# A change to a kernel

A Trainium2 kernel in raw Bass. Each change is traced through the code before it is run; then its result is given, and at the end why.

## The inputs

From the reference program:

~~~python
kernel_name = 'mk_gnn_preln_d2_gnn_r64_813fa7'
~~~

The reference program's inputs, by name, type and shape:

~~~text
x: float32 [100000, 128]
src: int32 [50000]
dst: int32 [50000]
edge_attr_16: float32 [50000, 16]
L0_gnn_Ws: float32 [3, 128, 128]
L0_gnn_att_src: float32 [3, 128]
L0_gnn_att_dst: float32 [3, 128]
L0_gnn_bias: float32 [3, 128]
L1_gnn_enc_w0: float32 [16, 128]
L1_gnn_enc_b0: float32 [128]
L1_gnn_w1_0: float32 [128, 256]
L1_gnn_b1_0: float32 [256]
L1_gnn_g0: float32 [256]
L1_gnn_be0: float32 [256]
L1_gnn_rm0: float32 [256]
L1_gnn_rv0: float32 [256]
L1_gnn_w2_0: float32 [256, 128]
L1_gnn_b2_0: float32 [128]
L1_gnn_enc_w: float32 [2, 16, 128]
L1_gnn_enc_b: float32 [2, 128]
L1_gnn_w1: float32 [2, 256, 256]
L1_gnn_b1: float32 [2, 256]
L1_gnn_g: float32 [2, 256]
L1_gnn_be: float32 [2, 256]
L1_gnn_rm: float32 [2, 256]
L1_gnn_rv: float32 [2, 256]
L1_gnn_w2: float32 [2, 256, 128]
L1_gnn_b2: float32 [2, 128]
~~~

## The kernel

This version passes the check below. Parts that the changes do not touch are left out, as marked.

~~~python
from contextlib import ExitStack
import concourse.bass as bass
from concourse import mybir
ALU = mybir.AluOpType
ACT = mybir.ActivationFunctionType
F32 = mybir.dt.float32
I32 = mybir.dt.int32
BF16 = mybir.dt.bfloat16
P = 128
J = 4
TN = P * J
U = 8
M = 3
BIG = 1e30
EPS_LN = 1e-5
EPS_BN = 1e-5
EPS_SM = 1e-16
SLOPE = 0.2
C = 128
H = 256
DE = 16
EA = DE + 1
A_PARTS = (0, 0, 0, 1, 1, 2)
W_PARTS = (0, 1, 2, 0, 1, 0)
KA = EA * len(A_PARTS)
CP = 132
def gnn_program(nc, x, src, dst, attr, Ws, a_src, a_dst, gat_b, enc_w0, enc_b0, w1_0, b1_0, g_0, be_0, rm_0,
                rv_0, w2_0, b2_0, enc_w, enc_b, w1, b1, g, be, rm, rv, w2, b2, out):
    N = x.shape[0]
    E = src.shape[0]
    NT = -(-N // TN)
    NT += -NT % 4
    LAST = N - TN
    R = -(-E // (P * U))
    R += 1 - R % 2
    ET = R * U
    ETP = ET + 2 * U
    NB_ = 4
    EB = ET // NB_
    NR = (NT + 1) * TN
    TRASH = NR - P
    SKIP = 2 * N
    assert EB * NB_ == ET and EB <= P and R >= 7 and NT >= 16
    def dram(name, shape, dt=F32):
        return nc.dram_tensor(name, shape, dt, kind="Internal").ap()
    h0_d = dram("h0_d", (N, C))
# ... lines 47 to 50 left out
    AW = [C + EA, C, C]
    agg_d = [[dram(f"agg{m}{b}_d", (NR, AW[m])) for b in range(2)] for m in range(M)]
    eaT_d = dram("eaT_d", (NT, KA, TN), BF16)
    msg_d = dram("msg_d", (R * P, U * C))
    x2_rows = xx2_d.rearrange("n (t c) -> (n t) c", t=2)
# ... lines 56 to 59 left out
    with ExitStack() as ctx:
        def sb(name, shape, dt=F32):
            return ctx.enter_context(nc.sbuf_tensor(name, shape, dt))
        def sem(name):
            return ctx.enter_context(nc.semaphore(name))
        def sems(name, n):
            return [sem(f"{name}{k}") for k in range(n)]
        ps = [ctx.enter_context(nc.psum_tensor(f"ps{k}", [P, 512], F32)) for k in range(8)]
        ident = sb("ident", [P, P])
        last_row = sb("last_row", [P, P])
        later = sb("later", [P, P])
        ones_row = sb("ones_row", [1, P])
        zeros = sb("zeros", [P, J * (C + EA)])
        mhalf = sb("mhalf", [P, U])
        trash_id = sb("trash_id", [P, 1])
        self_ea = sb("self_ea", [P, J, EA])
        W = sb("W", [P, M, C])
# ... lines 77 to 79 left out
        ENC = sb("ENC", [EA, M, C])
        ENCT = sb("ENCT", [P, M, EA])
        EP = sb("EP", [EA, M, H])
        EPP = sb("EPP", [EA, 3, M, H], BF16)
        EPS = sb("EPS", [KA, M, H], BF16)
        BN = sb("BN", [P, 5, M, 2])
        BNS = sb("BNS", [P, M, 2])
        BNT = sb("BNT", [P, M, 2])
        B2 = sb("B2", [P, M, C])
        GBC = sb("GBC", [P, M])
        GBR = sb("GBR", [1, M, C])
        AR = sb("AR", [P, 2, M, C])
        VC = sb("VC", [P, 2 * M])
        VR = sb("VR", [P, 2 * M, C])
        rowI = sb("rowI", [EB, 3, NB_, P], I32)
        keys = sb("keys", [P, 3, ET])
        META = sb("META", [P, 4, ET])
        cnt = sb("cnt", [P, ET])
        tmp = sb("tmp", [P, 2, ET])
        IDX = sb("IDX", [P, 7, ETP], I32)
        NEED = sb("NEED", [1, R], I32)
# ... lines 101 to 105 left out
        s_v = sem("s_v")
        s_gate = sem("s_gate")
        s_need = sem("s_need")
        n_idx = [0]
# ... lines 110 to 130 left out
        NW = len(weight_loads)
        block = ctx.enter_context(nc.Block())
        aX = sb("aX", [P, 4, J, C])
        aH = sb("aH", [P, 2, J, C])
        aT = sb("aT", [P, 2, 4, TN])
        aS = sb("aS", [P, 2, TN])
        aO = sb("aO", [P, 2, 2, J, C])
        aYG = sb("aYG", [P, 4, J, 2 * C])
# ... lines 139 to 152 left out
        NA = NT // 2
        def a_rounds(engine, a_pair, end):
            for p in range(3):
                a_pair(p, p % 2, p // 2, p == 0, False)
            with engine.Fori(1, end // 2) as i:
                a_pair(2 * i + 1, 1, i, False, False)
                a_pair(2 * i + 2, 0, i + 1, False, False)
            for p in range(2 * (end // 2) + 1, NA):
                a_pair(p, p % 2, p // 2, False, p == NA - 1)
# ... lines 162 to 196 left out
        RS = [(R + 1) // 2, R // 2]
        b_sc = [sems(f"b_sc{s}", U) for s in range(2)]
        b_names = ["b_fm", "b_gi", "b_d", "b_ne", "b_q", "b_e", "b_eu", "b_pr", "b_bn", "b_arg", "b_wx", "b_sw",
                   "b_acc", "b_tl", "b_bc", "b_cb", "b_tot", "b_rl", "b_a", "b_at", "b_atc", "b_h",
                   "b_th", "b_out", "b_oi", "b_mv", "b_ve", "b_rs", "b_nr", "b_xp"]
        (b_fm, b_gi, b_d, b_ne, b_q, b_e, b_eu, b_pr, b_bn, b_arg, b_wx, b_sw, b_acc, b_tl, b_bc, b_cb,
         b_tot, b_rl, b_a, b_at, b_atc, b_h, b_th, b_out, b_oi, b_mv, b_ve, b_rs, b_nr, b_xp) = [sem(n) for n in b_names]
        s_zero = sem("s_zero")
        s_eps = sem("s_eps")
        b_v = sem("b_v")
# ... lines 207 to 214 left out
        dK = sb("dK", [P, U])
        dGI = sb("dGI", [P, U], I32)
        dOI = sb("dOI", [P, U], I32)
        d_g = b_g[0]
        d_g0 = 32 * M * RS[0]
        d_a = sems("d_a", 2)
        d_at, d_k, d_gi, d_oi, d_t, d_s, d_acc, d_o = [
            sem(n) for n in ["d_at", "d_k", "d_gi", "d_oi", "d_t", "d_s", "d_acc", "d_o"]]
        fX = bXs
        fGI = sb("fGI", [P, 2, U], I32)
        fOI = sb("fOI", [P, 2, U], I32)
        f_gi = sem("f_gi")
        f_oi = sem("f_oi")
        f_g = sems("f_g", 2)
        f_st = sems("f_st", 2)
        f_ld = sems("f_ld", 2)
        def message_rows(r):
            return msg_d[bass.ds(r * P, P), :].rearrange("p (u c) -> p u c", u=U)
        def message_slot(s):
            return bO[:, :, s * C:(s + 1) * C]
        eG = aX[:, 0:2, :, :]
        eY = aX[:, 2:4, :, :]
        eA = bXd_flat[:, 0:4 * J * (C + EA)].rearrange("p (k b j c) -> p k b j c", k=2, b=2, j=J)
        eS = aO[:, 0, :, :, :]
        eE = sb("eE", [P, 2, J, KA])
        eQ = sb("eQ", [P, 2, 2 * J, EA])
        eB = sb("eB", [P, 2, 2 * J, EA], BF16)
        eHT = aS
        eET = sb("eET", [KA, 2, TN], BF16)
        eZ = aT[:, 0, :, :].rearrange("p (k h) n -> p k h n", k=2)
        eO = aH
        e_in = sems("e_in", 2)
        e_et = sems("e_et", 2)
        e_st = sems("e_st", 2)
        e_se = sems("e_se", 2)
        e_yi = sems("e_yi", 2)
        e_q = sem("e_q")
        e_s, e_tp, e_tc, e_z, e_zr, e_y, e_o, e_v = [
            sem(n) for n in ["e_s", "e_tp", "e_tc", "e_z", "e_zr", "e_y", "e_o", "e_v"]]
        def node_tile(t, buf):
            return buf[bass.ds(t * TN, TN), :].rearrange("(p j) c -> p j c", j=J)
        def last_tile(buf):
            return buf[LAST:N, :].rearrange("(p j) c -> p j c", j=J)
        def b_rounds(engine, b_round):
            for i in range(3):
                b_round(i, i % 2, i // 2)
            with engine.Fori(1, R // 2 - 1) as i:
                b_round(2 * i + 1, 1, i)
                b_round(2 * i + 2, 0, i + 1)
            b_round(R - 2, 1, R // 2 - 1)
            b_round(R - 1, 0, R // 2)
        @block.sync
        def _(sp):
            sp.wait_ge(s_pool, 1)
            full = E // P
            for k, (vec, off) in enumerate(((src, 0), (dst, 0), (dst, 1))):
                for b in range(NB_):
                    lo = b * EB
                    n = max(0, min(EB, (E - off) // P - lo))
                    if n:
                        sp.dma_start(rowI[0:n, k, b, :], vec[off + lo * P:off + (lo + n) * P]
                                     .rearrange("(t p) -> t p", p=P)).then_inc(s_idx, 16)
                        n_idx[0] += 1
                    rest = E - off - (lo + n) * P
                    if 0 <= n < EB and 0 < rest < P:
                        sp.dma_start(rowI[n:n + 1, k, b, 0:rest],
                                     vec[off + (lo + n) * P:E].rearrange("(t p) -> t p", t=1)).then_inc(s_idx, 16)
                        n_idx[0] += 1
            def tile_of(t):
                if isinstance(t, int) and (t + 1) * TN > N:
                    return last_tile
                return lambda buf: node_tile(t, buf)
            def stores_before(s, p, k):
                if isinstance(p, int) and 2 * p + k >= N // TN:
                    for kk in range(2):
                        sp.wait_ge(s[kk], 16 * (p + 1 + (kk < k)))
            def h0_out(p):
                for k in range(2):
                    stores_before(a_sh, p, k)
                    sp.wait_ge(a_h, 2 * J * p + J * (k + 1))
                    sp.dma_start(tile_of(2 * p + k)(h0_d), aH[:, k, :, :]).then_inc(a_sh[k], 16)
            def set_stores_before(s, p, q, k):
                if isinstance(p, int) and 2 * p + k >= N // TN:
                    for st in range(2):
                        for kk in range(2):
                            before = (p + 1 - st) // 2 + (st == q and kk < k)
                            sp.wait_ge(s[2 * st + kk], 16 * (before + 1))
            def yg_out(p, q):
                for k in range(2):
                    set_stores_before(a_sy, p, q, k)
                    sp.wait_ge(a_g, 2 * J * p + J * (k + 1))
                    sp.dma_start(tile_of(2 * p + k)(yg_d), aYG[:, 2 * q + k, :, :]).then_inc(a_sy[2 * q + k], 16)
            def a_pair(p, q, n, first, last):
                if not first and not last:
                    for k in range(2):
                        sp.wait_ge(a_y, 2 * (p - 1) + k + 1)
                        sp.wait_ge(a_xc[2 * (1 - q) + k], 16 * (n + q + 1))
                        sp.dma_start(aX[:, 2 * (1 - q) + k, :, :], tile_of(2 * p + 2 + k)(x)).then_inc(a_x[2 * (1 - q) + k], 16)
                for k in range(2):
                    sp.wait_ge(a_x[2 * q + k], 16 * (n + 1))
                    set_stores_before(a_xc, p, q, k)
                    sp.dma_start(tile_of(2 * p + k)(xx2_d[:, 0:C]), aX[:, 2 * q + k, :, :]).then_inc(a_xc[2 * q + k], 16)
                for m, (o, s) in enumerate(((x1_d, a_s1), (xx2_d[:, C:2 * C], a_s2))):
                    for k in range(2):
                        stores_before(s, p, k)
                        sp.wait_ge(a_o, 4 * p + 2 * m + k + 1)
                        sp.dma_start(tile_of(2 * p + k)(o), aO[:, k, m, :, :]).then_inc(s[k], 16)
                    if m == 0 and not (isinstance(p, int) and p < 2):
                        yg_out(p - 2, q)
                if not last:
                    h0_out(p + 1)
            for t in range(4):
                sp.dma_start(aX[:, t, :, :], node_tile(t, x)).then_inc(a_x[t], 16)
            sp.wait_ge(s_setup, 1)
            for g, q in enumerate(W_PARTS):
                sp.dma_start(EPS[g * EA:(g + 1) * EA, :, :], EPP[:, q, :, :]).then_inc(s_eps, 16)
            h0_out(0)
            a_rounds(sp, a_pair, NA - 4)
            yg_out(NA - 2, 0)
            yg_out(NA - 1, 1)
            for m in range(M):
                for b in range(2):
                    agg = agg_d[m][b]
                    n = J * AW[m]
                    sp.wait_ge(b_fm, m * R + 1)
                    with sp.Fori(0, NT + 1) as i:
                        sp.dma_start(agg[bass.ds(i * TN, TN), :].rearrange("(p j) c -> p (j c)", j=J),
                                     zeros[:, 0:n]).then_inc(s_zero, 16)
            def attrs(r, t0):
                for u in range(U):
                    left = E - (t0 + u) * P
                    if left > 0:
                        k = min(P, left)
                        sp.dma_start(dG[0:k, u, C:C + DE], attr[(t0 + u) * P:(t0 + u) * P + k, :]).then_inc(d_at, 16)
                    else:
                        sp.sem_inc(d_at, 16)
            def attr_round(r):
                sp.dma_start(dG[:, :, C:C + DE],
                             attr[bass.ds(r * (U * P), U * P), :].rearrange("(u p) c -> p u c", p=P)
                             ).then_inc(d_at, 16 * U)
            sp.wait_ge(s_dclr, 1)
            attr_round(0)
            with sp.Fori(1, R - 1) as i:
                sp.wait_ge(d_acc, U * i)
                attr_round(i)
            sp.wait_ge(d_acc, U * (R - 1))
            sp.wait_ge(d_at, 16 * U * (R - 1))
            attrs(R - 1, (R - 1) * U)
            for m in range(M):
                n0 = m * NT
                into = [g1_d, g2_d, out][m]
                def load_rows(k, t, m=m):
                    pick = tile_of(t)
                    own = pick(yg_d)[:, :, C:2 * C] if m == 0 else pick([None, g1_d, g2_d][m])
                    sp.dma_start(eG[:, k, :, :], own).then_inc(e_in[k], 16)
                    for b in range(2):
                        sp.dma_start(eA[:, k, b, :, 0:AW[m]], pick(agg_d[m][b])).then_inc(e_in[k], 16)
                def load_ea(k, t):
                    sp.dma_start(eET[:, k, :], eaT_d[bass.ds(t, 1), :, :].rearrange("o r n -> (o r) n")
                                 ).then_inc(e_et[k], 16)
                def load_y(k, t):
                    sp.dma_start(eY[:, k, :, :], tile_of(t)(yg_d)[:, :, 0:C]).then_inc(e_yi[k], 16)
                def e_out(p, more, m=m, n0=n0, into=into):
                    for k in range(2):
                        if isinstance(p, int) and 2 * p + k >= N // TN:
                            for kk in range(2):
                                sp.wait_ge(e_st[kk], 16 * (m * NA + p + 1 + (kk < k)))
                        sp.wait_ge(e_o, n0 + 2 * p + k + 1)
                        sp.dma_start(tile_of(2 * p + k)(into), eO[:, k, :, :]).then_inc(e_st[k], 16)
                        if more and m == M - 1:
                            load_y(k, 2 * p + 2 + k)
                def e_pair(p, first, more, m=m, n0=n0):
                    if more:
                        for k in range(2):
                            sp.wait_ge(e_s, n0 + 2 * p + k + 1)
                            load_rows(k, 2 * p + 2 + k)
                    if m == 0:
                        for k in range(2):
                            sp.wait_ge(e_tc, 4 * p + 2 * (k + 1))
                            sp.dma_start(eaT_d[bass.ds(2 * p + k, 1), :, :].rearrange("o r n -> (o r) n"),
                                         eET[:, k, :]).then_inc(e_se[k], 16)
                    if not first:
                        e_out(p - 1, True)
                    if more and m:
                        for k in range(2):
                            sp.wait_ge(e_z, 2 * (n0 + 2 * p + k + 1))
                            load_ea(k, 2 * p + 2 + k)
                if m:
                    def message_load(i, s, n, m=m):
                        sp.wait_ge(f_st[s], 16 * ((m - 1) * RS[s] + n + 1))
                        if not isinstance(i, int) or i > 1:
                            sp.wait_ge(d_acc, U * (m * R + i - 1))
                        sp.dma_start(message_slot(s), message_rows(i)).then_inc(f_ld[s], 16)
                    b_rounds(sp, message_load)
                for b in range(2):
                    sp.wait_ge(d_a[b], 16 * (U // 2) * R * (m + 1))
                if m == 0:
                    sp.wait_ge(s_zero, 16 * 2 * M * (NT + 1))
                else:
                    for k in range(2):
                        sp.wait_ge(e_st[k], 16 * (NA * m + 1))
                        sp.wait_ge(e_se[k], 16 * (NA + 1))
                for k in range(2):
                    load_rows(k, k)
                    if m:
                        load_ea(k, k)
                    if m == M - 1:
                        load_y(k, k)
                e_pair(0, True, True)
                with sp.Fori(1, NA - 3) as i:
                    e_pair(i, False, True)
                for p in range(NA - 3, NA):
                    e_pair(p, False, p < NA - 1)
                e_out(NA - 1, False)
            for k in range(2):
                sp.wait_ge(e_st[k], 16 * (NA * M + 1))
        @block.gpsimd
        def _(pool):
            pool.memset(rowI[:, 0:2, :, :], -1)
            pool.memset(rowI[:, 2, :, :], -2)
            pool.memset(ident[:, :], 0.0)
            pool.memset(last_row[:, :], 0.0)
            pool.memset(later[:, :], 1.0)
            pool.memset(ones_row[:, :], 1.0)
            pool.memset(zeros[:, :], 0.0)
            pool.memset(mhalf[:, :], -0.5)
            pool.memset(self_ea[:, :, :], 0.0)
            pool.memset(bXs[:, :, :, C:CP], 1.0)
            pool.memset(bXd[:, :, :, 2 * C:C + CP], 1.0)
            pool.memset(bCB[:, :, :], 0.0)
            pool.memset(bNC[:, :], 0.0)
            pool.memset(IDX[:, :, :], 0).then_inc(s_pool, 1)
            for s in a_sh + a_s1 + a_s2 + a_xc + a_sy + e_se + e_st:
                pool.sem_inc(s, 16)
            pool.wait_ge(s_pool, 1)
            pool.memset(self_ea[:, :, 0:1], 1.0)
            pool.memset(self_ea[:, :, DE:EA], 1.0)
            pool.affine_select(out=ident[:, :], in_=ident[:, :], compare_op=ALU.not_equal, fill=1.0, base=0,
                               pattern=[[-1, P]], channel_multiplier=1)
            pool.affine_select(out=last_row[:, :], in_=last_row[:, :], compare_op=ALU.not_equal, fill=1.0,
                               base=-(P - 1), pattern=[[0, P]], channel_multiplier=1)
            pool.affine_select(out=later[:, :], in_=later[:, :], compare_op=ALU.is_gt, fill=0.0, base=0,
                               pattern=[[1, P]], channel_multiplier=-1)
            pool.iota(trash_id[:, :], pattern=[[0, 1]], base=TRASH, channel_multiplier=1,
                      allow_small_or_imprecise_dtypes=True).then_inc(s_pool, 1)
            pool.wait_ge(s_w, 16 * NW)
            pool.tensor_scalar(BNS[:, :, :], BN[:, 3, :, :], EPS_BN, None, ALU.add).then_inc(s_pool, 1)
            pool.wait_ge(s_pool, 3)
            pool.tensor_tensor(BNT[:, :, :], BNS[:, :, :], mhalf[:, 0:2 * M].rearrange("p (m h) -> p m h", h=2),
                               ALU.pow).then_inc(s_pool, 1)
            def a_rstd(n, k, w):
                pool.wait_ge(a_mv, n)
                pool.sem_inc(s_gate, 1)
                pool.tensor_scalar(aVE[:, k, w, :], aMV[:, k, w, :, 1], EPS_LN, None, ALU.add).then_inc(a_pv, 1)
                pool.wait_ge(a_pv, n)
                pool.tensor_tensor(aRS[:, k, w, :], aVE[:, k, w, :], mhalf[:, 0:J], ALU.pow).then_inc(a_rs, 1)
            def a_pair(p, q, n, first, last):
                c = 2 if first else 4 * p
                if not last:
                    for k in range(2):
                        a_rstd(c + k + 1, k, 0)
                if not first:
                    for k in range(2):
                        a_rstd(c + 2 * (not last) + k + 1, k, 2 - q)
            for k in range(2):
                a_rstd(k + 1, k, 0)
            a_rounds(pool, a_pair, NA - 2)
            for k in range(2):
                a_rstd(4 * (NA - 1) + 2 + k + 1, k, 2)
            n_last = pool.to_reg(N - 1)
            lim2 = pool.to_reg(2 * N - 1)
            for s in a_sh + a_s1 + a_s2:
                pool.wait_ge(s, 16 * (NA + 1))
            for s in a_xc + a_sy:
                pool.wait_ge(s, 16 * (NA // 2 + 1))
            for m in range(M):
                r0 = m * R
                def b_rows(to, of, index, limit, signal):
                    pool.indirect_dma_start(to, None, of, bass.IndirectOffsetOnAxis(ap=index, axis=0),
                                            bounds_check=limit, oob_is_err=False).then_inc(signal, 16)
                def b_gather(i, s, m=m):
                    if not isinstance(i, int) or i > 1:
                        pool.wait_ge(b_rl, 2 * (m * R + i - 2) + 2)
                        if m < M - 1:
                            pool.wait_ge(b_xp, m * R + i - 1)
                    pool.wait_ge(b_gi, m * (R + 2) + i + 1)
                    pool.sem_inc(s_gate, 1)
                    two = m == M - 1
                    for u in range(U):
                        b_rows(bXs[:, s, u, 0:C], gat_src[m], bGI[:, s, two, u:u + 1], lim2 if two else n_last, b_g[s][u])
                        b_rows(bXd[:, s, u, (0 if two else C):2 * C], gat_dst[m], bGI[:, s, 1 - two, u:u + 1], n_last,
                               b_g[s][u])
                def b_deviations(i):
                    pool.wait_ge(b_mv, U * (i + 1) + i + 1)
                    pool.sem_inc(s_gate, 1)
                    pool.tensor_scalar(bRS[:, 0, :], bMV[:, :, 1], EPS_LN, None, ALU.add).then_inc(b_ve, 1)
                    pool.wait_ge(b_ve, i + 1)
                    pool.tensor_tensor(bRS[:, 1, :], bRS[:, 0, :], mhalf[:, 0:U], ALU.pow).then_inc(b_rs, 1)
                    pool.wait_ge(b_rs, i + 1)
                    pool.tensor_tensor(bNR[:, :], bRS[:, 1, :], bNG[:, :], ALU.mult).then_inc(b_nr, 1)
                def b_scatter(i, s, m=m):
                    r = m * R + i
                    pool.wait_ge(b_oi, r + 1)
                    for u in range(U):
                        pool.wait_ge(b_out, U * r + u + 1)
                        pool.sem_inc(s_gate, 1)
                        wid = 2 * C if m == M - 1 else C
                        pool.indirect_dma_start(gat_out[m], bass.IndirectOffsetOnAxis(ap=bOI[:, s, u:u + 1], axis=0),
                                                bOs[s][:, u, 0:wid], None, bounds_check=lim2 if m == 1 else n_last,
                                                oob_is_err=False).then_inc(b_sc[s][u], 16)
                def b_step(i, s, m=m):
                    if m == M - 1:
                        b_deviations(i)
                    if not isinstance(i, int) or i < R - 2:
                        b_gather(i + 2, s)
                    b_scatter(i, s)
                b_gather(0, 0)
                b_gather(1, 1)
                b_rounds(pool, lambda i, s, n: b_step(i, s))
                for s in range(2):
                    for u in range(U):
                        pool.wait_ge(b_sc[s][u], 16 * (m + 1) * RS[s])
            agg_last = pool.to_reg(NR - 1)
            pool.wait_ge(s_need, 1)
            pool.wait_ge(s_zero, 16 * 2 * M * (NT + 1))
            def add_rows(m, u, index):
                pool.indirect_dma_start(agg_d[m][u % 2], bass.IndirectOffsetOnAxis(ap=index, axis=0),
                                        dO[:, u, 0:AW[m]], None, bounds_check=agg_last,
                                        oob_is_err=True, compute_op=ALU.add).then_inc(d_a[u % 2], 16)
            def d_gather(r, u):
                if not isinstance(r, int) or r > 0:
                    pool.wait_ge(d_acc, U * (r - 1) + u + 1)
                pool.wait_ge(d_gi, r + 1)
                pool.sem_inc(s_gate, 1)
                pool.indirect_dma_start(dG[:, u, 0:C], None, gin_in[0],
                                        bass.IndirectOffsetOnAxis(ap=dGI[:, u:u + 1], axis=0),
                                        bounds_check=lim2, oob_is_err=False).then_inc(d_g[u], 16)
            def d_add(r, u):
                pool.wait_ge(d_oi, r + 1)
                pool.wait_ge(d_o, U * r + u + 1)
                if not isinstance(r, int) or U * r + u >= 2:
                    pool.wait_ge(d_a[u % 2], 16 * ((U // 2) * r + u // 2))
                pool.sem_inc(s_gate, 1)
                add_rows(0, u, dOI[:, u:u + 1])
            LAG = 3
            def d_step(r):
                for u in range(U + LAG):
                    if u < U:
                        d_gather(r, u)
                    if u >= LAG:
                        d_add(r - 1, u - LAG)
            for u in range(U):
                d_gather(0, u)
            d_step(1)
            with pool.Fori(2, R) as i:
                d_step(i)
            for u in range(U):
                d_add(R - 1, u)
            for m in range(1, M):
                f0 = [(m - 1) * RS[s] for s in range(2)]
                def messages_out(i, s, n, f0=f0):
                    pool.wait_ge(f_g[s], 16 * U * (f0[s] + n + 1))
                    pool.sem_inc(s_gate, 1)
                    pool.dma_start(message_rows(i), fX[:, s, :, 0:C]).then_inc(f_st[s], 16)
                def messages_in(i, s, n, m=m, f0=f0):
                    if not isinstance(i, int) or i > 1 or m > 1:
                        pool.wait_ge(f_st[s], 16 * (f0[s] + n))
                    pool.sem_inc(s_gate, 1)
                    pool.tensor_copy(fGI[:, s, :], IDX[:, 1, bass.ds(i * U, U)]).then_inc(f_gi, 1)
                    rows_of = pool.value_load(NEED[0:1, bass.ds(i, 1)], min_val=0, max_val=16 * NA)
                    for k in range(2):
                        pool.wait_ge(e_st[k], rows_of + 16 * ((m - 1) * NA + 2))
                    pool.wait_ge(f_gi, (m - 1) * R + i + 1)
                    pool.sem_inc(s_gate, 1)
                    for u in range(U):
                        pool.indirect_dma_start(fX[:, s, u, 0:C], None, gin_in[m],
                                                bass.IndirectOffsetOnAxis(ap=fGI[:, s, u:u + 1], axis=0),
                                                bounds_check=n_last, oob_is_err=False).then_inc(f_g[s], 16)
                    if not isinstance(i, int) or i > 0:
                        messages_out(i - 1, 1 - s, n - 1 + s)
                b_rounds(pool, messages_in)
                messages_out(R - 1, 0, R // 2)
                def f_add(i, s, n, m=m):
                    r = m * R + i
                    for b in range(2):
                        if m > 1 or not isinstance(i, int) or i > 1:
                            pool.wait_ge(d_a[b], 16 * (U // 2) * (r - 1))
                    pool.sem_inc(s_gate, 1)
                    pool.tensor_copy(fOI[:, s, :], IDX[:, 6, bass.ds(i * U, U)]).then_inc(f_oi, 1)
                    pool.wait_ge(f_oi, (m - 1) * R + i + 1)
                    for u in range(U):
                        pool.wait_ge(d_o, U * r + u + 1)
                        pool.wait_ge(d_a[u % 2], 16 * ((U // 2) * r + u // 2))
                        pool.sem_inc(s_gate, 1)
                        add_rows(m, u, fOI[:, s, u:u + 1])
                b_rounds(pool, f_add)
        @block.scalar
        def _(act):
            with nc.allow_non_contiguous_dma(reason="a few short vectors as columns"):
                for to, of in weight_loads:
                    act.dma_start(to, of).then_inc(s_w, 16)
            act.wait_ge(s_setup, 1)
            def normed(p, q, c):
                for k in range(2):
                    act.wait_ge(a_nm, c + k + 1)
                    act.wait_ge(a_sh[k], 16 * (p + 1))
                    for j in range(J):
                        act.activation(aH[:, k, j, :], aX[:, 2 * q + k, j, :], ACT.Relu, bias=aNM[:, k, 0, j:j + 1],
                                       scale=aRS[:, k, 0, j:j + 1]).then_inc(a_h, 1)
            def by_channel(p):
                for k in range(2):
                    act.wait_ge(a_tp, 2 * p + k + 1)
                    act.copy(aT[:, k, 0, :], ps[k][:, :]).then_inc(a_tc, 1)
            def normed_y(q, c, k):
                act.wait_ge(a_nm, c + k + 1)
                yg = aYG[:, 2 * q + k, :, :]
                for j in range(J):
                    act.activation(yg[:, j, C:2 * C], yg[:, j, 0:C], ACT.Relu,
                                   bias=aNM[:, k, 1 + q, j:j + 1], scale=aRS[:, k, 1 + q, j:j + 1]).then_inc(a_g, 1)
            def a_pair(p, q, n, first, last):
                c = 2 if first else 4 * p
                for m in range(M):
                    for k in range(2):
                        act.wait_ge(a_mm, 2 * M * p + 2 * m + k + 1)
                        act.activation(aS[:, k, :], ps[2 + k][:, :], ACT.Sigmoid,
                                       bias=GBC[:, m:m + 1]).then_inc(a_sg, 1)
                        if m:
                            act.wait_ge(a_bk, 2 * M * p + 2 * (m - 1) + k + 1)
                            act.wait_ge([a_s1, a_s2][m - 1][k], 16 * (p + 1))
                            act.copy(aO[:, k, m - 1, :, :], ps[4 + k][:, :].rearrange("p (j c) -> p j c", j=J)
                                     ).then_inc(a_o, 1)
                    if m < 2 and not (isinstance(p, int) and p < 2):
                        normed_y(q, 4 * p - 2, m)
                if not last:
                    normed(p + 1, 1 - q, c)
                    by_channel(p + 1)
            normed(0, 0, 0)
            by_channel(0)
            a_rounds(act, a_pair, NA - 2)
            for k in range(4):
                normed_y(k // 2, 4 * (NA - 1) + 2 * (k // 2), k % 2)
            for m in range(M):
                def b_round(i, s, n, m=m):
                    r = m * R + i
                    act.wait_ge(b_arg, r + 1)
                    act.activation(bW4[:, :, :], bARG[:, :, :], ACT.Exp).then_inc(b_wx, 1)
                    for h in range(2):
                        ins = act.activation(bXP[:, 4 * h:4 * h + 4, :], bXd[:, s, 4 * h:4 * h + 4, C:2 * C], ACT.Copy,
                                             bias=0.5)
                    ins.then_inc(b_xp, 1)
                    for h in range(2):
                        act.wait_ge(b_rl, 2 * r + h + 1)
                        for u in range(4 * h, 4 * h + 4):
                            act.activation(bA[:, u, :], bTOT[:, u, 0:C], ACT.Copy,
                                           scale=bRL[:, 1, u:u + 1]).then_inc(b_a, 1)
                        act.wait_ge(b_at, 2 * r + h + 1)
                        act.copy(bAT[:, 4 * h:4 * h + 4, :], ps[h][:, :].rearrange("p (u c) -> p u c", u=4)
                                 ).then_inc(b_atc, 1)
                    for h in range(2):
                        act.wait_ge(b_h, 2 * r + h + 1)
                        act.activation(bTH[:, 4 * h:4 * h + 4, :], ps[6 - 2 * h][:, :].rearrange("p (u c) -> p u c", u=4),
                                       ACT.Tanh, scale=0.5).then_inc(b_th, 1)
                    if m == M - 1:
                        act.wait_ge(b_nr, i + 1)
                        for u in range(U):
                            act.activation(bOs[s][:, u, C:2 * C], bOs[s][:, u, 0:C], ACT.Relu, bias=bNR[:, u:u + 1],
                                           scale=bRS[:, 1, u:u + 1]).then_inc(b_out, 1)
                b_rounds(act, b_round)
            for m in range(M):
                def d_round(r, m=m):
                    for u in range(U):
                        act.wait_ge(d_acc, U * r + u + 1)
                        if not isinstance(r, int) or r > 0:
                            act.wait_ge(d_a[u % 2], 16 * ((U // 2) * (r - 1) + u // 2 + 1))
                        act.copy(dO[:, u, 0:AW[m]], ps[2 + u % 4][:, 0:AW[m]]).then_inc(d_o, 1)
                if m == 0:
                    d_round(0)
                with act.Fori(1 if m == 0 else 0, R) as i:
                    d_round(m * R + i)
                n0 = m * NT
                def turned(p, m=m, n0=n0):
                    for k in range(2):
                        act.wait_ge(e_tp, n0 + 2 * p + k + 1)
                        if m == 0:
                            act.wait_ge(e_se[k], 16 * (p + 1))
                            act.copy(eET[:, k, :], ps[6 + k][0:KA, :]).then_inc(e_tc, 1)
                        act.copy(eHT[:, k, :], ps[k][:, :]).then_inc(e_tc, 1)
                def e_pair(p, more, m=m, n0=n0):
                    for k in range(2):
                        for h in range(2):
                            act.wait_ge(e_z, 2 * (n0 + 2 * p + k) + h + 1)
                            act.activation(eZ[:, k, h, :], ps[2 + 2 * k + h][:, :], ACT.Relu,
                                           bias=BNT[:, m, h:h + 1], scale=BNS[:, m, h:h + 1]).then_inc(e_zr, 1)
                    if more:
                        turned(p + 1)
                    if m < M - 1:
                        for k in range(2):
                            act.wait_ge(e_v, n0 + 2 * p + k + 1)
                            act.activation(eO[:, k, :, :], eO[:, k, :, :], ACT.Relu).then_inc(e_o, 1)
                turned(0)
                with act.Fori(0, NA - 1) as i:
                    e_pair(i, True)
                e_pair(NA - 1, False)
        @block.tensor
        def _(pe):
            def cols(b, u):
                return ps[b][:, u * P:(u + 1) * P]
# ... lines 722 to 745 left out
            def a_turn(p):
                for k in range(2):
                    pe.wait_ge(a_h, J * (2 * p + k + 1))
                    for j in range(J):
                        mm = pe.transpose(ps[k][:, j * P:(j + 1) * P], aH[:, k, j, :], ident[:, :])
                    mm.then_inc(a_tp, 1)
            def a_mul(p, m, k):
                if m == 0:
                    pe.wait_ge(a_tc, 2 * p + k + 1)
                else:
                    pe.wait_ge(a_xT, 2 * M * p + 2 * (m - 1) + k + 1)
                pe.matmul(ps[2 + k][:, :], W[:, m, :], aT[:, k, m, :], start=True, stop=True).then_inc(a_mm, 1)
            def a_back(p, m, k):
                pe.wait_ge(a_xT, 2 * M * p + 2 * m + k + 1)
                if m:
                    pe.wait_ge(a_o, 4 * p + 2 * (m - 1) + k + 1)
                for j in range(J):
                    mm = pe.transpose(ps[4 + k][:, j * P:(j + 1) * P], aT[:, k, m + 1, j * P:(j + 1) * P], ident[:, :])
                mm.then_inc(a_bk, 1)
            def a_pair(p, q, n, first, last):
                for k in range(2):
                    a_mul(p, 0, k)
                for m in range(M):
                    for k in range(2):
                        if m < M - 1:
                            a_mul(p, m + 1, k)
                        a_back(p, m, k)
                if not last:
                    a_turn(p + 1)
# ... lines 775 to 777 left out
            def b_keys(r):
                pe.wait_ge(b_fm, r + 1)
                for u in range(U):
                    pe.transpose(cols(2 + u // 4, u % 4), bFM[:, 0, u:u + 1].to_broadcast([P, P]), ident[:, :]
                                 ).then_inc(b_d, 1)
# ... lines 783 to 791 left out
                    def spread(u):
                        pe.wait_ge(b_tl, U * r + u + 1)
                        if u >= 3:
                            pe.wait_ge(b_cb, U * r + u - 2)
                        pe.matmul(bc_bank[u % 3][:, 0:C + 1], last_row[:, :], bTL[:, u, 0:C + 1],
                                  start=True, stop=True).then_inc(b_bc, 1)
# ... lines 798 to 825 left out
            for m in range(M):
                def keys_out(r):
                    pe.wait_ge(d_k, r + 1)
                    for u in range(U):
                        pe.transpose(cols(u // 4, u % 4), dK[:, u:u + 1].to_broadcast([P, P]), ident[:, :]
                                     ).then_inc(d_t, 1)
                def d_round(i):
                    keys_out(i)
                    for u in range(U):
                        pe.wait_ge(d_g[u], d_g0 + 16 * (i + 1))
                        if u == 0:
                            pe.wait_ge(d_at, 16 * U * (i + 1))
                        pe.wait_ge(d_s, U * i + u + 1)
                        if not isinstance(i, int) or U * i + u >= 4:
                            pe.wait_ge(d_o, U * i + u - 3)
                        pe.matmul(ps[2 + u % 4][:, 0:AW[0]], dS[:, u, :], dG[:, u, 0:AW[0]], start=True, stop=True
                                  ).then_inc(d_acc, 1)
                def f_round(i, s, n, m=m):
                    r = m * R + i
                    keys_out(r)
                    pe.wait_ge(f_ld[s], 16 * ((m - 1) * RS[s] + n + 1))
                    for u in range(U):
                        pe.wait_ge(d_s, U * r + u + 1)
                        pe.wait_ge(d_o, U * r + u - 3)
                        pe.matmul(ps[2 + u % 4][:, 0:C], dS[:, u, :], message_slot(s)[:, u, :], start=True, stop=True
                                  ).then_inc(d_acc, 1)
                if m == 0:
                    d_round(0)
                    with pe.Fori(1, R) as i:
                        d_round(i)
                else:
                    b_rounds(pe, f_round)
                n0 = m * NT
                tc = 2 if m == 0 else 1
                tc0 = 0 if m == 0 else NT
                def turn(p, m=m, n0=n0):
                    for k in range(2):
                        pe.wait_ge(e_s, n0 + 2 * p + k + 1)
                        if m == 0:
                            for j in range(J):
                                pe.transpose(ps[6 + k][0:KA, j * P:(j + 1) * P], eE[:, k, j, :], ident[:, :])
                        for j in range(J):
                            mm = pe.transpose(ps[k][:, j * P:(j + 1) * P], eS[:, k, j, :], ident[:, :])
                        mm.then_inc(e_tp, 1)
# ... lines 870 to 893 left out
                pe.wait_ge(s_eps, 16 * len(W_PARTS))
                with pe.Fori(0, NA - 1) as i:
                    e_pair(i, 1)
                e_pair(NA - 1, 0)
        @block.vector
        def _(v):
            done = [0]
            def link(ins):
                done[0] += 1
                ins.then_inc(s_v, 1)
                v.wait_ge(s_v, done[0])
# ... lines 905 to 932 left out
            link(v.tensor_scalar(NEED[:, :], NEED[:, :], 10, 4, ALU.arith_shift_right, ALU.logical_shift_left))
            v.sem_inc(s_need, 1)
            link(v.tensor_tensor(META[:, 1, 1:ET], keys[:, 1, 1:ET], ps[3][:, 0:ET - 1], ALU.not_equal))
            v.tensor_scalar(META[:, 2, :], META[:, 1, :], BIG, None, ALU.mult).then_inc(s_meta, 1)
# ... lines 937 to 958 left out
            for q in range(3):
                link(v.tensor_copy(EPP[:, q, :, :], EP[:, :, :]))
                if q < 2:
                    link(v.tensor_tensor(EP[:, :, :], EP[:, :, :], EPP[:, q, :, :], ALU.subtract))
            v.sem_inc(s_setup, 1)
            def stats(buf, k, w, slot):
                for j in range(J):
                    ins = v.bn_stats(aBS[:, k, w, j, :], buf[:, slot, j, 0:C])
                return ins
            def aggr(k, w):
                for j in range(J):
                    ins = v.bn_aggr(aMV[:, k, w, j, :], aBS[:, k, w, j, :])
                ins.then_inc(a_mv, 1)
            def shift(k, w, n):
                v.wait_ge(a_rs, n)
                v.scalar_tensor_tensor(out=aNM[:, k, w, :], in0=aMV[:, k, w, :, 0], scalar=-1.0, in1=aRS[:, k, w, :],
                                       op0=ALU.mult, op1=ALU.mult).then_inc(a_nm, 1)
            def a_stats(buf, w, q, c, loads=None):
                for k in range(2):
                    if loads is not None:
                        v.wait_ge(a_x[2 * q + k], 16 * (loads + 1))
                    ins = stats(buf, k, w, 2 * q + k)
                ins.then_inc(a_bs, 1)
                v.wait_ge(a_bs, c + 1)
                v.sem_inc(s_gate, 1)
                for k in range(2):
                    aggr(k, w)
            def add(p, m, k):
                v.wait_ge(a_sg, 2 * M * p + 2 * m + k + 1)
                if m:
                    v.wait_ge(a_xT, 2 * M * p + 2 * (m - 1) + k + 1)
                else:
                    v.wait_ge(a_tc, 2 * p + k + 1)
                v.tensor_tensor(aT[:, k, m + 1, :], aT[:, k, m, :], aS[:, k, :], ALU.add).then_inc(a_xT, 1)
# ... lines 993 to 1024 left out
            def steps(s, base, per):
                n = [0]
                def step(ins, wait=True):
                    n[0] += 1
                    ins.then_inc(s, 1)
                    if wait:
                        v.wait_ge(s, base + n[0])
                    return n[0] == per
                return step
            for m in range(M):
                vs, vd = VR[:, 2 * m, :], VR[:, 2 * m + 1, :]
                indices = IDX[:, 1:3, :] if m == M - 1 else IDX[:, 0:2, :]
                def b_begin(i, s, n, m=m, vs=vs, vd=vd, indices=indices):
                    v.tensor_copy(bNC[:, 0:1], bNC[:, U:U + 1])
                    v.tensor_copy(bFM[:, :, :], META[:, :, bass.ds(i * U, U)]).then_inc(b_fm, 1)
                    for u in range(U):
                        v.wait_ge(b_g[s][u], 32 * (m * RS[s] + n + 1))
                        v.tensor_tensor_reduce(bTL[:, u, 0:C], bXs[:, s, u, 0:C], vs, 1.0, 0.0, ALU.mult, ALU.add,
                                               bDT[:, 0, u:u + 1])
                        v.tensor_tensor_reduce(dO[:, u, 0:C], bXd[:, s, u, C:2 * C], vd, 1.0, 0.0, ALU.mult, ALU.add,
                                               bDT[:, 1, u:u + 1])
                        v.tensor_tensor_reduce(bSW[:, u, :], bXd[:, s, u, C:2 * C], vs, 1.0, 0.0, ALU.mult, ALU.add,
                                               bDT[:, 2, u:u + 1])
                    v.tensor_copy(bGI[:, s, :, :], indices[:, :, bass.ds(i * U + 2 * U, U)]).then_inc(b_gi, 1)
                def b_differ(r):
                    for u in range(U):
                        if u % 4 == 0:
                            v.wait_ge(b_d, U * r + u + 4)
                        v.tensor_scalar(bNE[:, u, :], ps[2 + u // 4][:, (u % 4) * P:(u % 4 + 1) * P], bFM[:, 0, u:u + 1], BIG,
                                        ALU.not_equal, ALU.mult).then_inc(b_ne, 1)
                def b_round(i, s, n, m=m, vs=vs, vd=vd):
# ... lines 1056 to 1064 left out
                    for u in range(U):
                        if u % 4 == 0:
                            v.wait_ge(b_e, U * r + u + 4)
                            v.sem_inc(s_gate, 1)
                        v.tensor_tensor_reduce(bTL[:, u, 0:P], bNE[:, u, :], ps[u // 4][:, (u % 4) * P:(u % 4 + 1) * P], 1.0,
                                               BIG, ALU.add, ALU.min, bNM[:, u:u + 1]).then_inc(b_eu, 1)
# ... lines 1071 to 1083 left out
                    def within(u):
                        v.wait_ge(b_acc, U * r + u + 1)
                        v.scalar_tensor_tensor(out=bTL[:, u, 0:C + 1], in0=bXd[:, s, u, C:2 * C + 1], scalar=bWS[:, u:u + 1],
                                               in1=ps[4 + u % 3][:, 0:C + 1], op0=ALU.mult, op1=ALU.add).then_inc(b_tl, 1)
                    def join(u):
                        v.wait_ge(b_bc, U * r + u + 1)
                        v.wait_ge(b_cb, U * r + u)
                        v.scalar_tensor_tensor(out=bTOT[:, u, 0:C + 1], in0=bCB[:, u, 0:C + 1], scalar=bW4[:, 2, u:u + 1],
                                               in1=bTL[:, u, 0:C + 1], op0=ALU.mult, op1=ALU.add).then_inc(b_tot, 1)
                        v.scalar_tensor_tensor(out=bCB[:, (u + 1) % U, 0:C + 1], in0=bCB[:, u, 0:C + 1],
                                               scalar=bW4[:, 3, u:u + 1], in1=[ps[7], ps[2], ps[3]][u % 3][:, 0:C + 1],
                                               op0=ALU.mult, op1=ALU.add).then_inc(b_cb, 1)
                        if u % 4 == 3:
                            v.wait_ge(b_tot, U * r + u + 1)
                            step(v.tensor_scalar(bRL[:, 0, u - 3:u + 1], bTOT[:, u - 3:u + 1, C], EPS_SM, None, ALU.add))
                            v.reciprocal(bRL[:, 1, u - 3:u + 1], bRL[:, 0, u - 3:u + 1]).then_inc(b_rl, 1)
# ... lines 1100 to 1109 left out
                    if not isinstance(n, int) or m * RS[s] + n > 0:
                        for u in range(U):
                            v.wait_ge(b_sc[s][u], 16 * (m * RS[s] + n))
                    v.sem_inc(s_gate, 1)
                    v.tensor_copy(bOI[:, s, :], IDX[:, 5 if m == 1 else 4, bass.ds(i * U, U)]).then_inc(b_oi, 1)
                    for h in range(2):
                        v.wait_ge(b_th, 2 * r + h + 1)
# ... lines 1117 to 1124 left out
                    else:
# ... lines 1126 to 1129 left out
                        step(ins)
                        v.sem_inc(s_gate, 1)
                        for u in range(U):
                            v.bn_aggr(bMV[:, u, :], bBS[:, u, :]).then_inc(b_mv, 1)
# ... lines 1134 to 1139 left out
                b_begin(0, 0, 0)
                v.wait_ge(b_fm, m * R + 1)
                b_differ(m * R)
                b_rounds(v, b_round)
# ... lines 1144 to 1148 left out
            link(v.memset(dG[:, :, C:C + DE], 0.0))
            v.sem_inc(s_dclr, 1)
            for m in range(M):
                if m == 0:
                    v.tensor_copy(dGI[:, :], IDX[:, 3, 0:U]).then_inc(d_gi, 1)
                def d_round(i, m=m):
                    r = m * R + i
                    v.tensor_copy(dK[:, :], keys[:, 0, bass.ds(i * U, U)]).then_inc(d_k, 1)
                    v.wait_ge(d_k, r + 1)
                    for u in range(U):
# ... lines 1159 to 1162 left out
                    if m == 0:
# ... lines 1164 to 1174 left out
                        v.wait_ge(d_c, 4 * i + 4)
                        v.tensor_scalar(IDX[:, 6, bass.ds(i * U, U)], bPR[:, :], trash_id[:, 0:1], None, ALU.add
                                        ).then_inc(d_ix, 1)
                        v.wait_ge(d_ix, i + 1)
                    v.wait_ge(d_s, U * (r + 1))
                    if m == 0:
                        for u in range(U):
                            v.wait_ge(d_g[u], d_g0 + 16 * (r + 1))
                        v.sem_inc(s_gate, 1)
                        v.tensor_copy(dGI[:, :], IDX[:, 3, bass.ds(i * U + U, U)]).then_inc(d_gi, 1)
                        if not isinstance(r, int) or r > 0:
                            for b in range(2):
                                v.wait_ge(d_a[b], 16 * (U // 2) * r)
                        v.sem_inc(s_gate, 1)
                        v.tensor_copy(dOI[:, :], IDX[:, 6, bass.ds(i * U, U)]).then_inc(d_oi, 1)
                if m == 0:
                    d_round(0)
                with v.Fori(1 if m == 0 else 0, R) as i:
                    d_round(i)
                n0 = m * NT
                def add_up(p, m=m, n0=n0):
                    for k in range(2):
                        v.wait_ge(e_in[k], 48 * (m * NA + p + 1))
                        v.tensor_tensor(eA[:, k, 0, :, 0:AW[m]], eA[:, k, 0, :, 0:AW[m]], eA[:, k, 1, :, 0:AW[m]],
                                        ALU.add).then_inc(e_a, 1)
                    if m == 0:
# ... lines 1201 to 1205 left out
                        def parts(q):
                            lo, n = A_PARTS.index(q), A_PARTS.count(q)
                            return halves[:, :, lo * EA:(lo + n) * EA].rearrange("p j (g a) -> p j g a", g=n)
# ... lines 1209 to 1224 left out
                def finish(p, m=m, n0=n0):
                    bias = B2[:, m, :].unsqueeze(1).to_broadcast([P, J, C])
                    for k in range(2):
                        v.wait_ge(e_y, n0 + 2 * p + k + 1)
                        v.wait_ge(e_st[k], 16 * (m * NA + p + 1))
                        v.tensor_tensor(eO[:, k, :, :], ps[6 + k][:, :].rearrange("p (j c) -> p j c", j=J), bias,
                                        ALU.add).then_inc(e_v, 1)
                    if m == M - 1:
                        for k in range(2):
                            v.wait_ge(e_v, n0 + 2 * p + k + 1)
                            v.wait_ge(e_yi[k], 16 * (p + 1))
                            v.tensor_tensor(eO[:, k, :, :], eO[:, k, :, :], eY[:, k, :, :], ALU.add).then_inc(e_o, 1)
                add_up(0)
                with v.Fori(0, NA - 1) as i:
                    add_up(i + 1)
                    finish(i)
                finish(NA - 1)
_INS = ["x", "src", "dst", "edge_attr_16", "L0_gnn_Ws", "L0_gnn_att_src", "L0_gnn_att_dst", "L0_gnn_bias",
# ... lines 1243 to 1245 left out
def kernel(**inputs):
    import numpy as _np
    import concourse.bacc as _bacc
    from concourse import mybir as _mybir
    from concourse.bass_utils import run_bass_kernel_spmd as _run
    nc = _bacc.Bacc("TRN2", target_bir_lowering=False, num_devices=1)
    arrays, args = {}, []
    for name in _INS:
        a = _np.ascontiguousarray(inputs[name])
        arrays[f"in_{name}_dram"] = a
        args.append(nc.dram_tensor(f"in_{name}_dram", a.shape, _mybir.dt.from_np(a.dtype), kind="ExternalInput").ap())
    shape = inputs["x"].shape
    args.append(nc.dram_tensor("out_0_dram", shape, _mybir.dt.float32, kind="ExternalOutput").ap())
# ... lines 1259 to 1262 left out
~~~

## The check

Each version is built for the chip and then run in the instruction-level simulator with its race detector on. The run must end, and the outputs must be finite and agree with the reference within bounds. A version can fail by a data race, a semaphore race, a deadlock, NaN or inf, wrong values, a read of memory that it has not written, or a refusal by the build. The simulator fills memory that was never written with NaN and refuses most reads of bytes that still belong to an earlier tile.

## Change 1, to the kernel above

~~~diff
--- before.py
+++ after.py
@@ -583,7 +583,7 @@
                     pool.tensor_copy(fGI[:, s, :], IDX[:, 1, bass.ds(i * U, U)]).then_inc(f_gi, 1)
                     rows_of = pool.value_load(NEED[0:1, bass.ds(i, 1)], min_val=0, max_val=16 * NA)
                     for k in range(2):
-                        pool.wait_ge(e_st[k], rows_of + 16 * ((m - 1) * NA + 2))
+                        pool.wait_ge(e_st[k], 16 * ((m - 1) * NA + 2))
                     pool.wait_ge(f_gi, (m - 1) * R + i + 1)
                     pool.sem_inc(s_gate, 1)
                     for u in range(U):
~~~

### Trace

1. The single hunk, in `messages_in` on the Pool queue, drops `rows_of` from the threshold of the waits on `e_st[0]` and `e_st[1]`. It touches the semaphores `e_st`, the gathers from `gin_in[m]` into `fX`, and the DRAM tensors that `e_out` stores. The `value_load` of `NEED` stays and its value is now unused.

2. Increments of `e_st[k]`. Pool adds one 16 at the start: `for s in a_sh + a_s1 + a_s2 + a_xc + a_sy + e_se + e_st: pool.sem_inc(s, 16)`. SP adds 16 per store in `e_out`: `sp.dma_start(tile_of(2 * p + k)(into), eO[:, k, :, :]).then_inc(e_st[k], 16)`, with `into = [g1_d, g2_d, out][m]`. After the store of pair p of layer m, the value is 16·(m·NA + p + 2). The final wait `16 * (NA * M + 1)` fits this count, with m = 2 and p = NA − 1.

3. Meaning of the old threshold. `NEED` is shifted right by 10 and left by 4: `v.tensor_scalar(NEED, NEED, 10, 4, arith_shift_right, logical_shift_left)`. One pair covers 2·TN = 1024 rows, so `rows_of` = 16·q with q a pair number, at most `16 * NA`. The old wait 16·((m−1)·NA + q + 2) equals the value after the store of pair q of layer m−1. The lines that fill `NEED` before the shift and define `gin_in` are left out. The printed arithmetic ties the gather of layer m to the stores of layer m−1, into `g1_d` for m = 1 and `g2_d` for m = 2.

4. New threshold by hand, m = 1: round 0 waits for 32, round R//2 for 32, round R−1 for 32. Every round is met once pair 0 of layer 0 has landed, rows 0 to 1023. For m = 2 every round waits for 16·(NA + 2), which is pair 0 of layer 1. With `NT >= 16`, NA is at least 8, so at least seven later pairs are not covered.

5. Can the new threshold be met by different increments? VectorE's `finish` waits `e_st[k] >= 16 * (m * NA + p + 1)` before writing `eO[:, k]`, and the store of pair p waits on `e_o` behind that write. Pair 1's store on slot k therefore issues only after pair 0's has reached 32. One DMA is in flight per semaphore, and 32 has a single meaning. This is the same value VectorE waits for at p = 1, so the semaphore itself is sound.

6. Does another wait in `messages_in` order the gathers behind the later stores? `pool.wait_ge(f_st[s], ...)` counts Pool's own `messages_out` stores. `pool.wait_ge(f_gi, ...)` counts Pool's copy into `fGI`. `messages_out` waits on `f_g`, the gathers themselves. None of these is raised by SP, ScalarE or VectorE in the node phase.

7. Does what precedes the loop on Pool order them? For m = 1 the previous instructions are `d_add(R - 1, u)`, which wait on `d_oi`, `d_o` and `d_a`. SP begins the node phase only after `sp.wait_ge(d_a[b], 16 * (U // 2) * R * (m + 1))`, so all `e_out` stores into `g1_d` come after these adds. Pool learns of them only through `e_st`. For m = 2 the preceding `f_add` rounds stand in the same relation to the `e_out` stores into `g2_d`.

8. Following it to the failure. After pair 0 lands, Pool issues eight gathers per round with indices `IDX[:, 1, ...]`, bounded by `n_last`. The rounds are throttled only by Pool's own copies, gathers and stores. Meanwhile each pair passes through loads, transposes, matmuls and activations before SP stores it. Any round whose q exceeds 0 reads rows of the layer's output that SP stores under `e_st` values Pool never waits for. The Trainium skill, DMA: Bandwidth & Descriptors, states that a DMA reading what another wrote needs a wait on that DMA's completion semaphore, and that nothing else orders them. Read and write of the same DRAM rows are unordered on every schedule.

9. Form of the report. If the gather runs first, it fetches never-written rows, NaN in the simulator, into `fX` and `msg_d`, and the store of that pair arrives afterwards unordered with the read. The conflict is met within the node phase of layer 0, long before `out` is written in layer 2.

10. Deadlock: a lower threshold only lets Pool pass earlier. SP's `message_load` waits on `f_st` after its node phase, which is then met sooner. No cycle arises. The unused `value_load` is still a legal instruction behind `s_need`, and no space or operand changes.

11. Weighing. The DRAM race between the gathers and the `e_out` stores of pairs 1 onward is certain whenever q > 0, which any edges reaching beyond row 1023 give. A report of unwritten memory at the gather is possible and ranks second. NaN in the output comes last. The forecast is a data race.

Verdict before the run: it fails with a data race (chance of passing: 3 in 100).

### Result

The version failed with a data race.

~~~text
RaceCondition: Single-core race (core 0)
WRITE(h0_d) without proper synchronization with prior op READ(h0_d) that updates f_g0 to 80, but this WRITE only waited on f_g0 >= 0. Both are SDMA packets (numbered per (queue, engine) ring, over the whole run, in the order their producers registered them): prior is packet #4316 on SWDGE queue 0 (qPoolDynamic) engine 4; current is packets on HWDGE queue of SP (qSPDynamicHW) engines 0,1,2,3,4,5,6,7,8,9,10,11,12,13,14,15 (#2466 on engine 0): different DMA queues, and nothing but a waited semaphore orders packets across queues. Remedy: wait the earlier DMA's semaphore before issuing the later on [cut]
Prior Instruction I-2947 :  PL DMACopy out=[dt.float32@bXs_set+528:[[2112, 128], [1, 128]]] in=[dt.float32@h0_d_set:[[128, 100000], [1, 128]], dt.int32@fGI_set+4:[[16, 128], [1, 1]], R[Pool_val_99999_1423]] queue=qPoolDynamic mode=Copy oob_is_err=False cce_op=AluOpType.bypass single_packet=False ant_dge_precooked=False  update:S[f_g0]+=16
Current Instruction I-720 :  SP DMACopy out=[dt.float32@h0_d_set:R[SP_tmp_718][[512, 128], [1, 512]], R64[SP_bcreg1_lo:SP_bcreg1_hi]] in=[dt.float32@aH_set:[[1024, 128], [1, 512]], R64[SP_bcreg1_lo:SP_bcreg1_hi]] queue=qSPDynamicHW mode=Copy oob_is_err=True cce_op=AluOpType.bypass single_packet=False ant_dge_precooked=True  update:S[e_st0]+=16
~~~

## Trying a fix

Steps 4 and 8 found it. READ(h0_d), `f_g0` at 80, is the fifth gather (`u` = 4) of round 0, m = 1; the WRITE raising `e_st0` is an `e_out` store. A fixed threshold must count the whole layer: 16·(m·NA + 1). The message is cut at its remedy.

~~~diff
--- before.py
+++ after.py
@@ -584,5 +584,5 @@
                     rows_of = pool.value_load(NEED[0:1, bass.ds(i, 1)], min_val=0, max_val=16 * NA)
                     for k in range(2):
-                        pool.wait_ge(e_st[k], 16 * ((m - 1) * NA + 2))
+                        pool.wait_ge(e_st[k], 16 * (m * NA + 1))
                     pool.wait_ge(f_gi, (m - 1) * R + i + 1)
                     pool.sem_inc(s_gate, 1)
~~~

Both waits now reach the value after pair NA − 1 of layer m − 1, so every store into the gathered tensor has landed, whatever the indices. The node phase of that layer needs no message gather of layer m, and SP loads layer m's messages only after it, so no cycle forms. Layer m's stores follow SP's wait for the same value, so they cannot fill the count. What remains is an ordering that left-out lines hide, which weighs little. Chance of passing: 95 in 100.

The patched version passed the check.

The run confirms that waiting for the whole of layer m − 1 removes the race, with no deadlock and no second fault; it was not run on a chip. The patch orders the read behind the stores, and orders more than the early rounds need. Early rounds lose their overlap with the node phase, which the `rows_of` term had allowed, while the static threshold is kept. The now unused `value_load` of `NEED` stays and could be removed.

## Why change 1 failed

The deciding rule is in the message and in the Trainium skill, DMA: Bandwidth & Descriptors: only a waited completion semaphore orders DMAs on different queues. Before the change, `rows_of` made each round wait for the store of the pair that `NEED` names. By that rule a chip would be harmed too, since a gather can fetch rows before the layer's output lands (not run on a chip).

The trace in hindsight. Steps 4 and 8 decided it, and the counts in steps 2 to 5 recount correctly.

Step 9 is false in "never-written rows, NaN in the simulator". The message names `h0_d`, which `h0_out` had already written for every tile, so an early gather reads stale finite rows. This also removes step 11's second-ranked unwritten read and its NaN.

The error came from taking the layer's output for a fresh tensor. The definitions of `g1_d` and `gin_in` are left out, but the message shows a gather of m = 1 reading `h0_d` and a store that raises `e_st0` writing it. Stores of layer 1 come after SP's waits on `f_st`, so that store is one of layer 0, into `g1_d`. The result settles the tie between the gathers and the `e_out` stores, which step 3 had drawn from arithmetic, and shows the conflict as early as round 0. The patched version bears out step 10 in part: even the full layer's count closes no cycle.

To carry over. When a change drops a runtime-loaded term from a wait threshold, compute which producer store the remaining constant stands for. Then check whether any other wait orders the consumer's gathers behind the later stores. Where none does, a constant that replaces such a term has to stand for the last store that any round may need.
